# A change to a kernel

A Trainium2 kernel in raw Bass. Each change is traced through the code before it is run; then its result is given, and at the end why.

## The inputs

From the reference program:

~~~python
kernel_name = 'mk_gps_d2_gnn_r32_a1f4c3'
~~~

The reference program's inputs, by name, type and shape:

~~~text
x: float32 [3125, 256]
src: int32 [53125]
dst: int32 [53125]
L0_gnn_eps_down: float32 []
L0_gnn_W1_down: float32 [256, 64]
L0_gnn_lng_down: float32 [64]
L0_gnn_lnb_down: float32 [64]
L0_gnn_W2_down: float32 [64, 256]
L0_gnn_eps_up: float32 []
L0_gnn_W1_up: float32 [256, 64]
L0_gnn_lng_up: float32 [64]
L0_gnn_lnb_up: float32 [64]
L0_gnn_W2_up: float32 [64, 256]
L0_gnn_ln1_g: float32 [256]
L0_gnn_ln1_b: float32 [256]
L0_gnn_ln2_g: float32 [256]
L0_gnn_ln2_b: float32 [256]
L0_gnn_dir_emb: float32 [2, 256]
L0_mix_Wqkv: float32 [768, 256]
L0_mix_ln1_g: float32 [256]
L0_mix_ln1_b: float32 [256]
L0_mix_W1: float32 [256, 256]
L0_mix_b1: float32 [256]
L0_mix_W2: float32 [256, 256]
L0_mix_b2: float32 [256]
L0_mix_ln2_g: float32 [256]
L0_mix_ln2_b: float32 [256]
L0_ffn_gamma: float32 [256]
L0_ffn_beta: float32 [256]
L0_ffn_Wr: float32 [256, 8]
L0_ffn_br: float32 [8]
L0_ffn_W1: float32 [8, 256, 512]
L0_ffn_b1: float32 [8, 512]
L0_ffn_W2: float32 [8, 512, 256]
L0_ffn_b2: float32 [8, 256]
L1_gnn_W1: float32 [256, 256]
L1_gnn_b1: float32 [256]
L1_gnn_W2: float32 [256, 256]
L1_gnn_att_src: float32 [256]
L1_gnn_att_dst: float32 [256]
L1_gnn_b2: float32 [256]
L1_mix_Wq: float32 [256, 256]
L1_mix_Wkv: float32 [512, 256]
L1_mix_Wproj: float32 [256, 256]
L1_mix_bproj: float32 [256]
L1_ffn_gate_w: float32 [256, 16]
L1_ffn_gate_b: float32 [16]
L1_ffn_w1: float32 [16, 256, 512]
L1_ffn_w2: float32 [16, 256, 512]
L1_ffn_w3: float32 [16, 512, 256]
~~~

## The kernel

This version passes the check below. Parts that the changes do not touch are left out, as marked.

~~~python
from contextlib import ExitStack
import concourse.bass as bass
from concourse import mybir
F32 = mybir.dt.float32
F32R = mybir.dt.float32r
BF16 = mybir.dt.bfloat16
F16 = mybir.dt.float16
I32 = mybir.dt.int32
ALU = mybir.AluOpType
ACT = mybir.ActivationFunctionType
AX = mybir.AxisListType
NODES = 3125
EDGES = 53125
C = 256
KC = C // 128
ROWS = 125
TILES = NODES // ROWS
GROUP = 5
GROUPS = TILES // GROUP
# ... lines 20 to 34 left out
START = 4
# ... lines 36 to 42 left out
def rows_dma(eng, out, in_, sem):
    eng.dma_start(out[0:DMA_ROWS], in_[0:DMA_ROWS]).then_inc(sem, 16)
    eng.dma_start(out[DMA_ROWS:ROWS], in_[DMA_ROWS:ROWS]).then_inc(sem, 16)
# ... lines 46 to 58 left out
        for sem in self.sems[self.stage % 2][:count]:
# ... lines 60 to 65 left out
    def sb(self, name, shape, dt=F32):
        return self.stack.enter_context(self.nc.sbuf_tensor(f"{self.stage}_{name}", list(shape), dt))
    def ps(self, name, shape=(128, 512), dt=F32):
        return self.stack.enter_context(self.nc.psum_tensor(f"{self.stage}_{name}", list(shape), dt))
    def sem(self, name):
        assert name not in self.signals
        self.signals[name] = self.unused.pop(0)
        return self.signals[name]
    def block(self, **how):
        return self.stack.enter_context(self.nc.Block(**how))
def carry(eng, tick):
    eng.nop().then_inc(tick, 1)
def layer_norm_stats(dve, nc, src, stats, mv, var_eps, n):
# ... lines 79 to 81 left out
    for u in range(n):
        nc.vector.bn_aggr(mv[:, u, :], stats[:, u, :])
    dve.drain()
    return nc.vector.tensor_scalar(var_eps[:], mv[:, :, 1], LN_EPS, None, ALU.add)
def layer_norm_affine(dve, nc, src, out, mv, std, rstd, std_ready, value, gain, shift):
    for u in range(GROUP):
        nc.vector.scalar_tensor_tensor(out(u), src(u), mv[:, u, 0:1], gain, ALU.subtract, ALU.mult)
# ... lines 89 to 92 left out
        last = nc.vector.scalar_tensor_tensor(out(u), out(u), rstd[:, u:u + 1], shift, ALU.mult, ALU.add)
# ... lines 94 to 106 left out
def transpose_group(nc, K, rows, banks):
    for k in range(KC):
        for u in range(GROUP):
            out = banks[k][:, u * ROWS:(u + 1) * ROWS] if u < 4 else banks[2][:, k * ROWS:(k + 1) * ROWS]
            last = nc.tensor.transpose(out, rows[:, u, k * 128:(k + 1) * 128], K.ident_f[0:ROWS, 0:ROWS])
    return last
# ... lines 113 to 116 left out
        last = nc.scalar.activation(dst[:, k, 4 * ROWS:GROWS], banks[2][:, k * ROWS:(k + 1) * ROWS], fn, **more)
# ... lines 118 to 139 left out
def after_first(eng, body):
    with eng.Fori(0, GROUPS // 2) as i:
# ... lines 142 to 163 left out
def pair_rows(K, sp, g, sem):
    tiles = slice(g * GROUP, (g + 1) * GROUP)
    view = K.pair[0:2 * NODES].rearrange("(n t p) c -> n p t c", n=2, p=ROWS)
    rows_dma(sp, K.XN[:, tiles, :], view[0, :, tiles, :], sem)
    rows_dma(sp, K.Y[:, tiles, :], view[1, :, tiles, :], sem)
def front(nc, K, stage, w_y, y_width, w_kv, w_q, y_scale, x_from=None, x_landed=None, next_sems=0, edges=None):
    with ExitStack() as st:
# ... lines 171 to 174 left out
        stats, mv = m.sb("stats", (ROWS, GROUP, 6)), m.sb("mv", (ROWS, GROUP, 2))
# ... lines 176 to 182 left out
        ps_t = [m.ps(f"ps_t{i}") for i in range(3)]
# ... lines 184 to 189 left out
        t_done, xt_ready, y_done, y_used, kv_done, kv_read, kv_exp, key_ready, key_used = (
            m.sem(n) for n in ("t_done", "xt_ready", "y_done", "y_used", "kv_done", "kv_read", "kv_exp",
# ... lines 192 to 200 left out
        def _(sp):
            def rows(g):
# ... lines 203 to 205 left out
                if x_from is not None:
                    rows_dma(sp, K.X[:, tiles, :],
# ... lines 208 to 223 left out
            for g in range(2, GROUPS):
                rows(g)
            if x_from is None:
                sp.wait_ge(var_ready, 1 + START)
                for n, group in enumerate((1, 2, 3)):
                    sp.wait_ge(x_added, group * 2 + START)
                    rows_dma(sp, K.tiles_in[n], K.adj[n:n + 1].rearrange("t p n -> (t p) n"), tile_in[n])
# ... lines 231 to 236 left out
        def _(dve):
# ... lines 238 to 245 left out
            def statistics(g, b):
# ... lines 247 to 255 left out
                layer_norm_stats(dve, nc, lambda u: K.X[:, g * GROUP + u, :], stats, mv, var_eps,
                                 GROUP).then_inc(var_ready, 1)
            def normalise(g, b):
# ... lines 259 to 261 left out
                dve.wait_ge(t_done, g + START)
                if edges is not None:
                    dve.wait_ge(xn_saved, g + START)
                for u in range(GROUP):
                    last = nc.vector.tensor_scalar(xn[:, u, :], K.X[:, g * GROUP + u, :], mv[:, u, 0:1],
# ... lines 267 to 275 left out
            def group(g, b, then):
# ... lines 277 to 313 left out
                if isinstance(g, int) and g == GROUPS - 1:
# ... lines 315 to 320 left out
            if edges is None:
                overlapped(dve, GROUPS, (statistics, normalise), group)
            else:
                statistics(0, 0)
                normalise(0, 0)
                for g in range(GROUPS - 1):
                    group(g, g % 2, lambda k: (statistics, normalise)[k](g + 1, (g + 1) % 2))
                group(GROUPS - 1, 0, lambda k: None)
        @block.gpsimd
        def _(pool):
# ... lines 331 to 340 left out
            if edges is not None:
                edges.numbers()
                for g in range(GROUPS):
                    save(g)
                    if g == GROUPS - 2:
                        edges.spread_spans(pool)
            else:
                for g in range(1, GROUPS):
                    add(g, g % 2)
        @block.scalar
        def _(act):
# ... lines 352 to 357 left out
            def transposed(g, b):
                act.wait_ge(t_done, g + 1 + START)
                copy_transposed(nc, xt[b], ps_t).then_inc(xt_ready, 1)
            def group(g, b, then):
# ... lines 362 to 377 left out
                for dst, fn in ((e_q, ACT.Exp), (r_q, ACT.Relu)):
                    last = copy_transposed(nc, dst, ps_t, fn)
                last.then_inc(q_read, 1)
            overlapped(act, GROUPS, (root, transposed), group)
        @block.tensor
        def _(pe):
# ... lines 384 to 392 left out
            def transposes(g, b):
                pe.wait_ge(xn_ready, g + 1 + START)
                pe.wait_ge(q_read, g + START)
                transpose_group(nc, K, xn, ps_t).then_inc(t_done, 1)
            def transposed(g, b):
                pe.wait_ge(xt_ready, g + 1 + START)
            def group(g, b, then):
# ... lines 400 to 417 left out
                for h in range(KC):
                    if h == 1:
                        key_value_sum(g, GROUP - 1)
                        if isinstance(g, int) and g == GROUPS - 1:
                            zero_bank(nc, K, acc, KC * 129, start=False).then_inc(sum_done, 1)
                    last = matmul_group(nc, ps_t, h, lambda k: wq[:, k, h * 128:(h + 1) * 128], xt[b])
                last.then_inc(q_done, 1)
            overlapped(pe, GROUPS, (transposes, transposed), group)
class MixDown:
    def __init__(self, nc, stack, D):
        def sb(name, shape):
            return stack.enter_context(nc.sbuf_tensor("md_" + name, list(shape), F32))
# ... lines 430 to 439 left out
    def load(self, sp, sem):
# ... lines 441 to 452 left out
        for n, row in enumerate((D[mix + "ln1_g"], D[mix + "ln2_g"], D[gnn + "ln1_g"])):
            sp.dma_start(self.wide[:, n, :], row.partition_broadcast(ROWS)).then_inc(sem, 16)
        sp.dma_start(self.flat[:], D[mix + "shift_rows"]).then_inc(sem, 16)
def mix_and_down(nc, K, D):
    W, N = K.md, (TILES + 1) // 2
    WIDE = 2 * ROWS
    with ExitStack() as st:
# ... lines 460 to 468 left out
        row, zr = ([m.sb(f"{n}{i}", (ROWS, 2, C)) for i in range(3)] for n in ("row", "zr"))
        den = m.sb("den", (ROWS, 2, KC, HPB))
        stats, mv = m.sb("stats", (ROWS, 2, 6)), m.sb("mv", (ROWS, 2, 2))
# ... lines 472 to 493 left out
        def _(sp):
            for i in range(EARLY):
                if i == 2:
                    sp.wait_ge(att_done, N + START)
                rows_dma(sp, K.adj_in[i], K.adj_t[i:i + 1].rearrange("t p n -> (t p) n"), first_in[i])
# ... lines 499 to 501 left out
        def _(dve):
# ... lines 503 to 507 left out
            def moments(s, n, src, which):
# ... lines 509 to 512 left out
                for u in range(n):
                    v.bn_aggr(mv[:, u, :], stats[:, u, :])
                dve.drain()
                v.tensor_scalar(neg[which][:, s % 4, 0:n], mv[:, 0:n, 0], -1.0, None, ALU.mult)
                v.tensor_scalar(var[which][:, s % 4, 0:n], mv[:, 0:n, 1], LN_EPS, None,
# ... lines 518 to 557 left out
            for s in range(-3, N + 6):
# ... lines 559 to 570 left out
                if live(s):
                    dve.wait_ge(row_done, s + 1 + START)
                    moments(s, tiles(s)[1], row[s % 3], ROW)
# ... lines 574 to 578 left out
        def _(act):
# ... lines 580 to 626 left out
            def rectified(s):
# ... lines 628 to 631 left out
                nc.scalar.activation(row[s % 3][:, 0:n, :], ps_w[0:ROWS, 0:n * C].rearrange("p (u c) -> p u c", c=C),
                                     ACT.Relu).then_inc(row_done, 1)
            def rectified(s):
# ... lines 635 to 638 left out
                nc.scalar.activation(row[s % 3][:, 0:n, :], ps_w[0:ROWS, 0:n * C].rearrange("p (u c) -> p u c", c=C),
                                     ACT.Relu).then_inc(row_done, 1)
            def rows(s):
# ... lines 642 to 644 left out
                normalise(s, zr[s % 3], row[s % 3], ROW, zr_done)
# ... lines 646 to 819 left out
class Edges:
    def __init__(self, nc, stack, banks):
        def sb(name, shape, dt=F32):
            return stack.enter_context(nc.sbuf_tensor("edges_" + name, list(shape), dt))
# ... lines 824 to 838 left out
        self.ends, self.row = sb("ends", (1, 2, WINS)), sb("row", (1, 2, WINS))
# ... lines 840 to 912 left out
    def chunks(self, dve):
        v, row, table, most = self.nc.vector, self.row, self.table, self.most_chunks
        v.tensor_scalar(row[:, 0, :], self.ends[:, 1, :], -1.0, float(CHUNK_ROWS), ALU.mult, ALU.add)
        dve.drain()
        v.tensor_scalar(row[:, 0, :], row[:, 0, :], float(CHUNKS), None, ALU.min)
        dve.drain()
        v.tensor_tensor(row[:, 1, :], self.ends[:, 0, :], row[:, 0, :], ALU.subtract)
        v.tensor_copy(table[:, 0:WINS], row[:, 0, :])
        dve.drain()
        v.tensor_reduce(most[:], row[:, 1, :], AX.X, ALU.max)
# ... lines 923 to 927 left out
def build_adjacency(nc, K, D):
    with ExitStack() as st:
# ... lines 930 to 940 left out
        ps_t = [m.ps(f"ps_t{i}", (128, 1024), BF16) for i in range(3)]
# ... lines 942 to 948 left out
        weights_in = m.sem("weights_in")
        more_ready, more_used = ([m.sem(n + str(i)) for i in range(2)] for n in ("more_ready", "more_used"))
        keyed, one_ready, win_done, win_read, t_done, t_read, stored, t_stored, tile_used = (
            m.sem(n) for n in ("keyed", "one_ready", "win_done", "win_read", "t_done", "t_read",
# ... lines 953 to 955 left out
        def _(sp):
            K.md.load(sp, weights_in)
            def store(t, b):
                sp.wait_ge(win_read, t * WPT + WPT + START)
                rows_dma(sp, K.adj[bass.ds(t, 1)].rearrange("t p n -> (t p) n"),
                         adj[b][:].rearrange("p t d -> p (t d)"), stored)
            def store_turned(t, b):
                sp.wait_ge(t_read, t + 1 + START)
                rows_dma(sp, K.adj_t[bass.ds(t, 1)].rearrange("t p n -> (t p) n"), adj_t[b][:], t_stored)
# ... lines 965 to 984 left out
            sp.wait_ge(weights_in, K.md.LOADS * 16 + START)
# ... lines 986 to 1022 left out
        def _(act):
# ... lines 1024 to 1043 left out
            def turned_copy(t, b, n):
                if n == 0:
                    act.wait_ge(t_done, t * 2 + 1 + START)
                    act.wait_ge(turn_used, t + 1 + START)
                nc.scalar.activation(
                    adj_t[b][:, n * 8 * ROWS:(n + 1) * 8 * ROWS].rearrange("p (u s) -> p u s", s=ROWS),
                    ps_t[n][0:ROWS, 0:8 * 128].rearrange("p (u s) -> p u s", s=128)[:, :, 0:ROWS],
# ... lines 1051 to 1055 left out
            def last_copy(t, b):
                act.wait_ge(t_done, t * 2 + 2 + START)
                nc.scalar.activation(adj_t[b][:, 24 * ROWS:NODES], ps_t[0][0:ROWS, 0:ROWS], ACT.Copy).then_inc(t_read, 1)
# ... lines 1059 to 1081 left out
        def _(pe):
# ... lines 1083 to 1104 left out
            def turn(t, b):
                pe.wait_ge(win_read, t * WPT + WPT + START)
                pe.wait_ge(t_read, t + START)
                for s in range(24):
                    last = nc.tensor.transpose(ps_t[s // 8][0:ROWS, (s % 8) * 128:(s % 8) * 128 + ROWS],
                                               adj[b][:, s, :], K.ident_b[0:ROWS, 0:ROWS])
                last.then_inc(t_done, 1)
# ... lines 1112 to 1117 left out
            def turn_last(t, b):
                pe.wait_ge(turned, t * 3 + 1 + START)
                nc.tensor.transpose(ps_t[0][0:ROWS, 0:ROWS], adj[b][:, 24, :],
                                    K.ident_b[0:ROWS, 0:ROWS]).then_inc(t_done, 1)
# ... lines 1122 to 1138 left out
def load_tiles(sp, buffers, source, arrived, used, loaded=False):
    def load(t, c):
        rows_dma(sp, buffers[c], source[bass.ds(t, 1)].rearrange("t p n -> (t p) n"), arrived[c])
# ... lines 1142 to 1160 left out
        def sb(name, shape):
            return stack.enter_context(nc.sbuf_tensor("gu_" + name, list(shape), F32))
# ... lines 1163 to 1177 left out
def gin_up(nc, K):
# ... lines 1179 to 1181 left out
    with ExitStack() as st:
# ... lines 1183 to 1196 left out
        def _(sp):
            def load(t):
                rows_dma(sp, adj_t[t % RING], K.adj_t[t:t + 1].rearrange("t p n -> (t p) n"), arrived[t % RING])
# ... lines 1200 to 1247 left out
        def _(dve):
# ... lines 1249 to 1251 left out
            for t in range(TILES):
# ... lines 1253 to 1263 left out
                if 14 <= t < 14 + 2 * GROUPS:
# ... lines 1265 to 1300 left out
class Slots:
    def __init__(self, nc, m, K, X, banks, hots):
        self.nc, self.K, self.X = nc, K, X
# ... lines 1304 to 1324 left out
        nc, X, L0 = self.nc, self.X, self.X.layer == 0
# ... lines 1326 to 1335 left out
    def count(self, pe):
        nc, K, X = self.nc, self.K, self.X
# ... lines 1338 to 1351 left out
        two_by_two(pe, GROUPS, place)
        zero_bank(nc, K, self.ps_r, 2 * S, start=False).then_inc(self.rows_found, 1)
    def find(self, dve):
        nc, K, X, L0 = self.nc, self.K, self.X, self.X.layer == 0
# ... lines 1356 to 1440 left out
        with dve.Fori(1, GROUPS // 2) as i:
            hots(i * 2, 0, i)
            hots(i * 2 + 1, 1, i)
        hots(GROUPS - 1, 0, GROUPS // 2)
        dve.wait_ge(self.rows_found, 1 + START)
        at, empty, to, from_ = (place_f[:, i, :] for i in range(4))
# ... lines 1447 to 1463 left out
def settle(nc, K, D, X):
    W, E, N = K.gu, X.n, (TILES + 1) // 2
    WIDE = 2 * ROWS
    with ExitStack() as st:
        m = Memory(nc, st, "settle", K.banks)
        wr, bias = m.sb("wr", (128, KC, E)), m.sb("bias", (ROWS, E))
        hid, row, zr, z = ([m.sb(f"{n}{i}", (ROWS, 2, w)) for i in range(3)]
                           for n, w in (("hid", 64), ("row", C), ("zr", C), ("z", C)))
# ... lines 1472 to 1475 left out
        mv = m.sb("mv", (ROWS, 4, 3, 2, 2))
# ... lines 1477 to 1483 left out
        ps_w, ps_t = ([m.ps(f"{n}{i}") for i in range(2)] for n in ("ps_w", "ps_t"))
# ... lines 1485 to 1496 left out
        w_in, weights_in, cols_in = (m.sem(n) for n in ("w_in", "weights_in", "cols_in"))
        stored = [m.sem(f"stored{i}") for i in range(3)]
        zh_done, turned, hid_t_done, w_done, w_used, zr_done, scaled, added, z_done, t_done, xt_done, l_done, l_used = (
            m.sem(n) for n in ("zh_done", "turned", "hid_t_done", "w_done", "w_used", "zr_done", "scaled", "added",
                               "z_done", "t_done", "xt_done", "l_done", "l_used"))
# ... lines 1502 to 1511 left out
        def _(sp):
# ... lines 1513 to 1516 left out
            for e in range(X.ring):
                X.load(sp, D, e, e, weights_in)
            for s in range(N):
                t, n = tiles(s)
                sp.wait_ge(z_done, s + 1 + START)
                rows_dma(sp, K.rows_dram[t:t + n].rearrange("t p c -> p t c"), z[s % 3][:, 0:n, :], stored[s % 3])
            sp.wait_ge(w_in, 32 + START)
            sp.wait_ge(cols_in, 32 + START)
            sp.wait_ge(weights_in, X.ring * X.parts * 16 + START)
# ... lines 1526 to 1528 left out
        def _(dve):
            v = nc.vector
            def moments(s, step, src, which):
# ... lines 1532 to 1535 left out
                for u in range(n):
                    last = v.bn_aggr(mv[:, step % 4, which, u, :], stats[:, u, :])
# ... lines 1538 to 1546 left out
            def rows(s, step):
# ... lines 1548 to 1551 left out
                v.tensor_tensor(row[s % 3][:, 0:n, :], ps_w[s % 2][0:ROWS, 0:n * C].rearrange("p (u c) -> p u c", c=C),
                                K.X1[:, t:t + n, :], ALU.add).then_inc(w_used, 1)
                dve.drain()
                v.tensor_scalar(row[s % 3][:, 0:n, :], row[s % 3][:, 0:n, :], 0.0, None, ALU.max)
                dve.drain()
                return moments(s, step, lambda u: row[s % 3][:, u, :], ROW)
# ... lines 1558 to 1573 left out
            def shifts(step):
# ... lines 1575 to 1584 left out
                v.scalar_tensor_tensor(shift[:, at], mv[:, at, :, :, 0], -1.0, rstd[:, at], ALU.mult,
                                       ALU.mult).then_inc(shift_ready, 1)
            v.memset(mv[:], 0.0)
# ... lines 1588 to 1618 left out
        def _(act):
# ... lines 1620 to 1633 left out
            def turned_rows(s):
                wide = tiles(s)[1] * ROWS
                act.wait_ge(t_done, s + 1 + START)
                if s >= 2:
                    act.wait_ge(l_done, s - 1 + START)
                for k in range(KC):
                    last = nc.scalar.activation(xt[s % 2][:, k, 0:wide], ps_t[s % 2][:, k * WIDE:k * WIDE + wide],
# ... lines 1641 to 1647 left out
            def rows(s, step):
                if s >= 3:
                    act.wait_ge(added, s - 2 + START)
                normalise(s, step, zr[s % 3], lambda u: row[s % 3][:, u, :], ROW, zr_done)
            def out(s, step):
                if s >= 3:
                    act.wait_ge(t_done, s - 2 + START)
# ... lines 1655 to 1657 left out
            def roots(step):
                at = step % 4
                act.wait_ge(mv_ready, step + 1 + START)
                nc.scalar.activation(std[:, at, OUT, :], mv[:, at, OUT, :, 1], ACT.Sqrt, bias=guards[:, 1:2],
                                     scale=1.0 + LN_EPS)
                nc.scalar.activation(std[:, at, HID:OUT, :], mv[:, at, HID:OUT, :, 1], ACT.Sqrt,
# ... lines 1664 to 1679 left out
                if live(s - 7):
                    out(s - 7, s)
            act.wait_ge(gap_ready, 1 + START)
            nc.scalar.activation(grown[:], gap[:], ACT.Exp).then_inc(grown_ready, 1)
        @block.gpsimd
        def _(pool):
            p = nc.gpsimd
            p.memset(guards[:, 0:1], LN_EPS)
            p.memset(guards[:, 1:2], LN_EPS * LN_EPS).then_inc(guards_made, 1)
            def gain(s):
                n = tiles(s)[1]
                pool.wait_ge(zr_done, s + 1 + START)
                p.tensor_tensor(zr[s % 3][:, 0:n, :], zr[s % 3][:, 0:n, :],
                                W.wide[:, 0, :].unsqueeze(1).broadcast_to([ROWS, n, C]), ALU.mult).then_inc(scaled, 1)
            def add(s):
                t, n = tiles(s)
                pool.wait_ge(scaled, s + 1 + START)
                p.tensor_tensor(K.X[:, t:t + n, :], K.X[:, t:t + n, :], zr[s % 3][:, 0:n, :], ALU.add).then_inc(added, 1)
            for s in range(N + 9):
                if live(s - 5):
                    gain(s - 5)
                    add(s - 5)
                if s == 8:
                    slots.number(pool)
                    K.banks.arm(pool, EXPERTS_SEMS)
        @block.tensor
        def _(pe):
            def turn(s):
                pe.wait_ge(zh_done, s + 1 + START)
                if s >= 1:
                    pe.wait_ge(hid_t_done, s + START)
                for u in range(tiles(s)[1]):
                    last = nc.tensor.transpose(ps_h[0:64, u * ROWS:(u + 1) * ROWS], zh[s % 2][:, u, :],
                                               K.ident_f[0:ROWS, 0:ROWS])
                last.then_inc(turned, 1)
            def rows(s):
                t, n = tiles(s)
                pe.wait_ge(hid_t_done, s + 1 + START)
                if s >= 2:
                    pe.wait_ge(w_used, s - 1 + START)
                for u in range(n):
                    last = nc.tensor.matmul(ps_w[s % 2][0:ROWS, u * C:(u + 1) * C],
                                            hid_t[s % 2][:, u * ROWS:(u + 1) * ROWS], W.w2[:], start=True, stop=True)
                last.then_inc(w_done, 1)
            def turn_rows(s):
                pe.wait_ge(z_done, s + 1 + START)
                if s >= 2:
                    pe.wait_ge(xt_done, s - 1 + START)
                for k in range(KC):
                    for u in range(tiles(s)[1]):
                        last = nc.tensor.transpose(ps_t[s % 2][:, k * WIDE + u * ROWS:k * WIDE + (u + 1) * ROWS],
                                                   z[s % 3][:, u, k * 128:(k + 1) * 128], K.ident_f[0:ROWS, 0:ROWS])
                last.then_inc(t_done, 1)
            def logits(s):
                n = tiles(s)[1]
                pe.wait_ge(xt_done, s + 1 + START)
                if s >= 2:
                    pe.wait_ge(l_used, s - 1 + START)
                for u in range(n):
                    for k in range(KC):
                        last = nc.tensor.matmul(ps_l[s % 2][0:ROWS, u * E:(u + 1) * E],
                                                xt[s % 2][:, k, u * ROWS:(u + 1) * ROWS], wr[:, k, :],
                                                start=(k == 0), stop=(k == KC - 1))
                last.then_inc(l_done, 1)
            pe.wait_ge(w_in, 32 + START)
            for s in range(N + 9):
                if live(s - 2):
                    rows(s - 2)
                if live(s - 8):
                    logits(s - 8)
                if live(s - 1):
                    turn(s - 1)
                if live(s - 7):
                    turn_rows(s - 7)
            slots.count(pe)
def route(nc, K, D, X, sums):
    E = X.n
    with ExitStack() as st:
        m = Memory(nc, st, "route1", K.banks)
        wr = m.sb("wr", (128, KC, E))
# ... lines 1760 to 1766 stand in the diff
        at_f = m.sb("at_f", (ROWS, TILES, 8))
        gap, grown, denom = (m.sb(n, (ROWS, TILES)) for n in ("gap", "grown", "denom"))
        ps_t = [m.ps(f"ps_t{i}") for i in range(3)]
        ps_l = [m.ps(f"ps_l{i}") for i in range(2)]
        slots = Slots(nc, m, K, X, [m.ps(n) for n in ("ps_p", "ps_s", "ps_r")], hot_buffers(m, X))
        pick, gate = slots.pick, slots.gate
# ... lines 1773 to 1780 stand in the diff
            sp.dma_start(wr[:], D["L1_ffn_gate_w"].rearrange("(k p) o -> p k o", p=128)).then_inc(w_in, 16)
            sp.dma_start(bias[:], D["L1_ffn_gate_b"].partition_broadcast(ROWS)).then_inc(w_in, 16)
            def weights(e):
                X.load(sp, D, e, e, weights_in)
            shares = [X.ring * n // (GROUPS + 1) for n in range(GROUPS + 2)]
            for e in range(shares[1]):
                weights(e)
            sp.dma_start(sums[NODES:NODES + ROWS], K.X[:, 0, :]).then_inc(kept, 16)
# ... lines 1789 to 1801 stand in the diff
        @block.gpsimd
        def _(pool):
            slots.number(pool)
            K.banks.arm(pool, EXPERTS_SEMS)
        @block.vector
        def _(dve):
            v = nc.vector
            def prepare(g):
                layer_norm_stats(dve, nc, lambda u: K.X[:, g * GROUP + u, :], stats, mv, var_eps,
                                 GROUP).then_inc(var_ready, 1)
# ... lines 1812 to 1822 stand in the diff
                lo = g * GROUP
                dve.wait_ge(l_done, g + 1 + START)
                v.tensor_tensor(logit[:, lo:lo + GROUP, :],
                                ps_l[g % 2][0:ROWS, 0:GROUP * E].rearrange("p (u e) -> p u e", e=E),
                                bias[:].unsqueeze(1).broadcast_to([ROWS, GROUP, E]), ALU.add).then_inc(l_used, 1)
                dve.drain()
                for t in range(lo, lo + GROUP):
                    v.max(top[:, t, :], logit[:, t, :])
                dve.drain()
                for t in range(lo, lo + GROUP):
                    v.max_index(top_at[:, t, :], top[:, t, :], logit[:, t, :])
            prepare(0)
            prepare(1)
            dve.wait_ge(w_in, 32 + START)
            for g in range(GROUPS):
                if g + 2 < GROUPS:
                    prepare(g + 2)
                choose(g)
            v.tensor_tensor(gap[:], top[:, :, 1], top[:, :, 0], ALU.subtract).then_inc(gap_ready, 1)
            dve.drain()
            v.tensor_copy(at_f[:], top_at[:])
            dve.drain()
            for n in range(2):
                v.tensor_tensor(pick[:, :, n, :], K.number_f[0:ROWS, 0:E].unsqueeze(1).broadcast_to([ROWS, TILES, E]),
                                at_f[:, :, n:n + 1].broadcast_to([ROWS, TILES, E]), ALU.is_equal)
            dve.wait_ge(grown_ready, 1 + START)
            v.tensor_scalar(denom[:], grown[:], 1.0, None, ALU.add)
            dve.drain()
            v.reciprocal(denom[:], denom[:])
            dve.drain()
            v.tensor_copy(gate[:, :, 0], denom[:])
            v.tensor_tensor(gate[:, :, 1], grown[:], denom[:], ALU.mult)
            dve.drain()
            slots.find(dve)
        @block.scalar
        def _(act):
            def root(g):
                act.wait_ge(var_ready, g + 1 + START)
                nc.scalar.activation(std[:], var_eps[:], ACT.Sqrt).then_inc(std_ready, 1)
            def columns(g):
                act.wait_ge(t_done, g + 1 + START)
                if g >= 2:
                    act.wait_ge(l_done, g - 1 + START)
                copy_transposed(nc, xt[g % 2], ps_t).then_inc(xt_ready, 1)
            root(0)
            root(1)
            for g in range(GROUPS):
                columns(g)
                if g + 2 < GROUPS:
                    root(g + 2)
            act.wait_ge(gap_ready, 1 + START)
            nc.scalar.activation(grown[:], gap[:], ACT.Exp).then_inc(grown_ready, 1)
        @block.tensor
        def _(pe):
            pe.wait_ge(w_in, 32 + START)
# ... lines 1878 to 1884 stand in the diff
                    pe.wait_ge(l_used, g - 1 + START)
                for u in range(GROUP):
                    for k in range(KC):
                        last = nc.tensor.matmul(ps_l[g % 2][0:ROWS, u * E:(u + 1) * E],
                                                xt[g % 2][:, k, u * ROWS:(u + 1) * ROWS], wr[:, k, :],
                                                start=(k == 0), stop=(k == KC - 1))
                last.then_inc(l_done, 1)
            turn(0)
            for g in range(GROUPS):
                if g + 1 < GROUPS:
                    turn(g + 1)
                logits(g)
            slots.count(pe)
def in_steps(eng, count, first, step):
    first()
    with eng.Fori(0, count // 8 - 1) as i:
        for r in range(8):
            step(i * 8 + r, r, i)
    for r in range(8):
        step(count - 8 + r, r, count // 8 - 1)
def is_tile(t, X):
    return not isinstance(t, int) or t < X.slot_tiles
def experts(nc, K, D, X, sums, next_sems, landed_x=None):
    L0, H = X.layer == 0, X.hidden
    HB = H // 128
    with ExitStack() as st:
        m = Memory(nc, st, f"experts{X.layer}", K.banks)
        rows = [m.sb(f"rows{i}", (128, C)) for i in range(8)]
        xt = [m.sb(f"xt{i}", (128, KC, 128)) for i in range(2)]
        ups = [[m.sb(f"up{n}_{i}", (128, X.up_width)) for n in range(len(X.ups))] for i in range(2)]
        downs = [m.sb(f"down{i}", (128, X.down_width)) for i in range(2)]
        gate = [m.sb(f"gate{i}", (128, HB * 128)) for i in range(2)]
        hid = [m.sb(f"hid{i}", (128, HB * 128)) for i in range(2)]
        out = [m.sb(f"out{i}", (128, C)) for i in range(4)]
        ps_t = [m.ps(f"ps_t{i}") for i in range(2)]
        ps_h = [[m.ps(f"ps_h{n}_{i}") for n in range(len(X.ups))] for i in range(2)]
        ps_o = [m.ps(f"ps_o{i}") for i in range(2)]
        rows_in, scattered = X.rows_in, X.scattered
        weights_in = [m.sem(f"weights_in{i}") for i in range(2)]
        turned, xt_ready, h_done, h_ready, hid_ready, o_done, o_used, out_ready, out_free = (
            m.sem(n) for n in ("turned", "xt_ready", "h_done", "h_ready", "hid_ready", "o_done", "o_used", "out_ready",
                               "out_free"))
        landed, up_copied, down_copied = (m.sem(n) for n in ("landed", "up_copied", "down_copied"))
        tick = m.sem("tick")
        block = m.block(no_gpsimd_drain=True)
        def place_of(eng, t):
            return eng.value_load(K.place[:, bass.ds(t, 1)], min_val=0, max_val=X.ring - 1)
        @block.sync
        def _(sp):
            for e in range(X.ring, X.n):
                end = sp.value_load(K.ends[:, e - X.ring:e - X.ring + 1], min_val=0, max_val=X.slot_tiles)
                sp.wait_ge(up_copied, end + START)
                carry(sp, tick)
                sp.wait_ge(down_copied, end + START)
                carry(sp, tick)
                X.load(sp, D, e, e - X.ring, weights_in[e % 2])
                if e > X.ring:
                    sp.wait_ge(weights_in[(e - 1) % 2], ((e - 1 - X.ring) // 2 + 1) * X.parts * 16 + START)
                    sp.nop().then_inc(landed, 1)
            if X.n > X.ring:
                sp.wait_ge(weights_in[(X.n - 1) % 2], (X.n - X.ring) // 2 * X.parts * 16 + START)
                sp.nop().then_inc(landed, 1)
            if landed_x is not None:
                for b in range(4):
                    sp.wait_ge(scattered[b], X.slot_tiles // 4 * 16)
                pair_rows(K, sp, 0, landed_x)
        @block.gpsimd
        def _(pool):
            table = K.rows_dram.rearrange("t p c -> (t p) c")
            def gather(t):
                if t >= 8:
                    pool.wait_ge(turned, t - 7 + START)
                    carry(pool, tick)
                nc.gpsimd.indirect_dma_start(
                    out=rows[t % 8][:], out_offset=None, in_=table,
                    in_offset=bass.IndirectOffsetOnAxis(ap=K.slot_src[:, t:t + 1], axis=0)).then_inc(rows_in[t % 8], 16)
            def scatter(t):
                pool.wait_ge(out_ready, t + 1 + START)
                carry(pool, tick)
                nc.gpsimd.indirect_dma_start(
# ... lines 1965 to 1980 left out
        def _(pe):
            def turn(t, r, i):
                pe.wait_ge(rows_in[r % 8], (i + r // 8 + 1) * 16)
                for k in range(KC):
                    last = nc.tensor.transpose(ps_t[r % 2][:, k * 128:(k + 1) * 128], rows[r % 8][:, k * 128:(k + 1) * 128],
# ... lines 1986 to 2020 left out
        def _(act):
            def move(t, r):
                if not L0:
                    act.wait_ge(turned, t + 1 + START)
                    nc.scalar.activation(xt[r % 2][:].rearrange("p k s -> p (k s)"), ps_t[r % 2][:, 0:C],
# ... lines 2026 to 2064 left out
        def _(dve):
# ... lines 2066 to 2098 left out
            def move(t, r):
                if L0:
                    dve.wait_ge(turned, t + 1 + START)
                    for k in range(KC):
                        last = nc.vector.tensor_scalar(xt[r % 2][:, k, :], ps_t[r % 2][:, k * 128:(k + 1) * 128],
# ... lines 2104 to 2122 left out
def middle(nc, K, D):
    half = 13
    PIECES = 5
    with ExitStack() as st:
# ... lines 2127 to 2133 left out
        att, row = ([m.sb(f"{n}{i}", (ROWS, C)) for i in range(2)] for n in ("att", "row"))
# ... lines 2135 to 2145 left out
        row_ready, row_turned, xt_ready, y_done, y_used, src_done, src_read, wide_ready = (
            m.sem(n) for n in ("row_ready", "row_turned", "xt_ready", "y_done", "y_used", "src_done", "src_read",
# ... lines 2148 to 2155 left out
        def _(sp):
# ... lines 2157 to 2159 left out
            rows_dma(sp, K.tiles_in[3], K.adj[3:4].rearrange("t p n -> (t p) n"), arrived[3])
# ... lines 2161 to 2163 left out
            for t in range(4, TILES):
                sp.wait_ge(widened, (t - 3) * PIECES + START)
                rows_dma(sp, K.tiles_in[t % 4], K.adj[t:t + 1].rearrange("t p n -> (t p) n"), arrived[t % 4])
            for c in range(4):
                last = max(t for t in range(TILES) if t % 4 == c)
                sp.wait_ge(widened, (last + 1) * PIECES + START)
                rows_dma(sp, K.cnt[c], K.adj_t[c:c + 1].rearrange("t p n -> (t p) n"), count_in[c])
# ... lines 2171 to 2211 left out
        def _(pe):
# ... lines 2213 to 2237 left out
            def turn_row(t):
                pe.wait_ge(row_ready, t + 1 + START)
                if t >= 1:
                    pe.wait_ge(xt_ready, t + START)
                for k in range(KC):
                    last = nc.tensor.transpose(ps_xt[:, k * ROWS:(k + 1) * ROWS], row[t % 2][:, k * 128:(k + 1) * 128],
# ... lines 2244 to 2284 left out
        def _(dve):
# ... lines 2286 to 2318 left out
            for i in range(TILES + 2):
# ... lines 2320 to 2339 left out
                if live(n):
                    if n >= 2:
                        dve.wait_ge(row_turned, n - 1 + START)
                    v.tensor_scalar(row[n % 2][:], acc[:], 0.0, None, ALU.max).then_inc(row_ready, 1)
# ... lines 2344 to 2347 left out
                if 1 <= i <= GROUPS:
# ... lines 2349 to 2352 left out
def gat(nc, K, D):
    quads = [(a, min(a + 4, TILES)) for a in range(0, TILES, 4)]
    NQ = len(quads)
    with ExitStack() as st:
# ... lines 2357 to 2365 left out
        ps_t = [m.ps(f"ps_t{i}") for i in range(4)]
        ps_o = [m.ps(f"ps_o{i}") for i in range(2)]
        arrived = [m.sem(f"in{i}") for i in range(4)]
        b_in, scored, first_exp, exped, weighed, t_done, t_read, o_done, o_used = (
            m.sem(n) for n in ("b_in", "scored", "first_exp", "exped", "weighed", "t_done",
# ... lines 2371 to 2474 left out
        def _(act):
            def exponentials(t, b):
                act.wait_ge(scored, t + 1 + START)
                if not isinstance(t, int) or t >= 2:
                    act.wait_ge(t_done, (t - 1) * NQ + START)
# ... lines 2480 to 2483 left out
            def move(t):
                for n, (a, z) in enumerate(quads):
                    act.wait_ge(t_done, t * NQ + n + 1 + START)
                    nc.scalar.activation(prob_t[:, a * ROWS:z * ROWS], ps_t[n % 4][0:ROWS, 0:(z - a) * ROWS],
# ... lines 2488 to 2500 left out
        def _(pe):
            def tile(t, b, i):
                pe.wait_ge(weighed, t + 1 + START)
                for n, (a, z) in enumerate(quads):
                    pe.wait_ge(t_read, t * NQ + max(n - 3, 0) + START)
                    for s in range(a, z):
                        last = nc.tensor.transpose(ps_t[n % 4][0:ROWS, (s - a) * ROWS:(s - a + 1) * ROWS],
                                                   prob[b][:, s * ROWS:(s + 1) * ROWS], K.ident_f[0:ROWS, 0:ROWS])
                    last.then_inc(t_done, 1)
# ... lines 2510 to 2519 left out
def program(nc, D, result):
    X0, X1 = Experts(0), Experts(1)
    slots = 128 * max(X0.slot_tiles, X1.slot_tiles)
    K = Kept()
    K.D = D
    K.adj = nc.dram_tensor("adjacency", (TILES, ROWS, TILES * ROWS), BF16).ap()
    K.adj_t = nc.dram_tensor("adjacency_t", (TILES, ROWS, NODES), BF16).ap()
    K.rows_dram = nc.dram_tensor("expert_rows", (TILES, ROWS, C), F32).ap()
    K.pair = nc.dram_tensor("pair", (2 * NODES + 128, C), F32).ap()
    K.banks = Banks(nc)
    for n, X in enumerate((X0, X1)):
        X.rows_in, X.scattered = K.banks.zero[12 * n:12 * n + 8], K.banks.zero[12 * n + 8:12 * n + 12]
    with ExitStack() as all_:
        def sb(stack, name, shape, dt=F32):
            return stack.enter_context(nc.sbuf_tensor(name, list(shape), dt))
        K.X = sb(all_, "X", (ROWS, TILES, C))
        K.ident_f, K.ident_b = sb(all_, "ident_f", (128, 128)), sb(all_, "ident_b", (128, 128), BF16)
        K.number_row, K.number_f = sb(all_, "number_row", (128, 128), F16), sb(all_, "number_f", (128, 128))
        K.zeros, K.ones = sb(all_, "zeros", (1, 512)), sb(all_, "ones", (128, 128))
        K.DEG, K.DINV, K.AT_DST = (sb(all_, n, (ROWS, TILES)) for n in ("DEG", "DINV", "AT_DST"))
        K.slot_gate = sb(all_, "slot_gate", (128, slots // 128))
        K.slot_src, K.slot_dst = (sb(all_, n, (128, slots // 128), I32) for n in ("slot_src", "slot_dst"))
        K.place, K.loads, K.ends = (sb(all_, n, (1, 64), I32) for n in ("place", "loads", "ends"))
        K.kv = sb(all_, "kv", (128, KC, KVW))
        constants(nc, K)
        K.ffn_cols = sb(all_, "ffn_cols", (128, 2, KC))
# ... lines 2546 to 2628 left out
~~~

## The check

Each version is built for the chip and then run in the instruction-level simulator with its race detector on. The run must end, and the outputs must be finite and agree with the reference within bounds. A version can fail by a data race, a semaphore race, a deadlock, NaN or inf, wrong values, a read of memory that it has not written, or a refusal by the build. The simulator fills memory that was never written with NaN and refuses most reads of bytes that still belong to an earlier tile.

## Change 1, to the kernel above

~~~diff
--- before.py
+++ after.py
@@ -1760,7 +1760,7 @@
         bias = m.sb("bias", (ROWS, E))
         stats, mv = m.sb("stats", (ROWS, GROUP, 6)), m.sb("mv", (ROWS, GROUP, 2))
         var_eps, std, rstd = (m.sb(n, (ROWS, GROUP)) for n in ("var_eps", "std", "rstd"))
-        row = [m.sb(f"row{i}", (ROWS, GROUP, C)) for i in range(2)]
+        row = [m.sb(f"row{i}", (ROWS, GROUP, C)) for i in range(4)]
         xt = [m.sb(f"xt{i}", (128, KC, GROWS)) for i in range(2)]
         logit = m.sb("logit", (ROWS, TILES, E))
         top, top_at = m.sb("top", (ROWS, TILES, 8)), m.sb("top_at", (ROWS, TILES, 8), mybir.dt.uint32)
@@ -1773,8 +1773,7 @@
         w_in, var_ready, std_ready, row_ready, saved, t_done, xt_ready, l_done, l_used, gap_ready, grown_ready = (
             m.sem(n) for n in ("w_in", "var_ready", "std_ready", "row_ready", "saved", "t_done", "xt_ready",
                                "l_done", "l_used", "gap_ready", "grown_ready"))
-        weights_in, kept = m.sem("weights_in"), m.sem("kept")
-        tick = m.sem("tick")
+        weights_in, kept, first_saved = m.sem("weights_in"), m.sem("kept"), m.sem("first_saved")
         block = m.block()
         @block.sync
         def _(sp):
@@ -1789,13 +1788,14 @@
             sp.dma_start(sums[NODES + ROWS:NODES + 128], K.X[0:128 - ROWS, 0, :]).then_inc(kept, 16)
             for g in range(GROUPS):
                 tiles = slice(g * GROUP, (g + 1) * GROUP)
+                sp.wait_ge(row_ready, g + 1 + START)
+                rows_dma(sp, K.rows_dram[g * GROUP:(g + 1) * GROUP].rearrange("t p c -> p t c"), row[g % 4],
+                         saved if g else first_saved)
                 rows_dma(sp, sums[0:NODES].rearrange("(t p) c -> p t c", p=ROWS)[:, tiles, :], K.X[:, tiles, :], kept)
-                sp.wait_ge(row_ready, g + 1 + START)
-                rows_dma(sp, K.rows_dram[g * GROUP:(g + 1) * GROUP].rearrange("t p c -> p t c"), row[g % 2], saved)
                 for e in range(shares[g + 1], shares[g + 2]):
                     weights(e)
-                sp.wait_ge(saved, g * 32 + 32 + START)
-                carry(sp, tick)
+            sp.wait_ge(first_saved, 32 + START)
+            sp.wait_ge(saved, (GROUPS - 1) * 32 + START)
             sp.wait_ge(w_in, 32 + START)
             sp.wait_ge(weights_in, X.ring * X.parts * 16 + START)
             sp.wait_ge(kept, 32 + GROUPS * 32 + START)
@@ -1812,11 +1812,11 @@
                 dve.wait_ge(std_ready, g + 1 + START)
                 v.reciprocal(rstd[:], std[:])
                 dve.drain()
-                if g >= 2:
-                    dve.wait_ge(t_done, g - 1 + START)
-                    dve.wait_ge(saved, (g - 1) * 32 + START)
+                if g >= 4:
+                    dve.wait_ge(t_done, g - 3 + START)
+                    dve.wait_ge(first_saved, 32 + START)
                 for u in range(GROUP):
-                    last = v.tensor_scalar(row[g % 2][:, u, :], K.X[:, g * GROUP + u, :], mv[:, u, 0:1],
+                    last = v.tensor_scalar(row[g % 4][:, u, :], K.X[:, g * GROUP + u, :], mv[:, u, 0:1],
                                            rstd[:, u:u + 1], ALU.subtract, ALU.mult)
                 last.then_inc(row_ready, 1)
             def choose(g):
@@ -1878,7 +1878,7 @@
             def turn(g):
                 pe.wait_ge(row_ready, g + 1 + START)
                 pe.wait_ge(xt_ready, g + START)
-                transpose_group(nc, K, row[g % 2], ps_t).then_inc(t_done, 1)
+                transpose_group(nc, K, row[g % 4], ps_t).then_inc(t_done, 1)
             def logits(g):
                 pe.wait_ge(xt_ready, g + 1 + START)
                 if g >= 2:
~~~

### Trace

1. The hunks in order.
 a. `row` grows from `range(2)` to `range(4)`, each (ROWS, GROUP, C) fp32.
 b. Semaphore `tick` goes and `first_saved` comes.
 c. On sync, the wait on `row_ready` and the store of `row[g % 4]` into `K.rows_dram` move ahead of the store of `K.X` into `sums`. Group 0 signals `first_saved`, the others `saved`. The per-group wait on `saved` and `carry(sp, tick)` go. Two waits are added at the end.
 d. On Vector, the guard becomes `g >= 4`, with waits on `t_done` at `g - 3` and on `first_saved` at 32, and the write goes to `row[g % 4]`.
 e. On Tensor, `transpose_group` reads `row[g % 4]`.

2. Indices. GROUPS = 25 / 5 = 5, so g runs 0 to 4 and the slots are 0, 1, 2, 3, 0. Writer (`row[g % 4][:, u, :]`), transposer and storing DMA all use `g % 4`. Only slot 0 is used twice, by groups 0 and 4. No use with `% 2` of `row` is left in `route`; `xt[g % 2]` and `ps_l[g % 2]` are other buffers, with guards not in the diff.

3. Does Vector overwrite slot 0 too early? At g = 4 it waits `t_done >= 1 + START` and `first_saved >= 32 + START`. `turn(0)` gives the first increment of `t_done` on its last transpose. The Trainium skill's TensorE page states that matmuls start and complete in program order, and a transpose is a matmul there, so all ten reads of slot 0 by group 0 are over. The tensor reader is closed by the value 1.

4. The other reader of slot 0 is the store of group 0. `rows_dma` issues two DMAs, partitions 0 to DMA_ROWS and the rest, each with `.then_inc(sem, 16)`. With `saved if g else first_saved`, g = 0 chooses `first_saved`, so it gets exactly 16 + 16 = 32 and nothing else. Could another DMA fill part of that count? The Trainium skill's DMA page warns that two DMAs in flight on one semaphore let an intermediate value pass early. Here 32 is the full total of the two DMAs concerned, and groups 1 to 4 increment another semaphore. The wait means both halves are complete.

5. Groups 2 and 3 lose the old waits on `t_done` and `saved`. Those protected slots 0 and 1 from reuse; now group 2 writes slot 2 and group 3 writes slot 3, each for the first time. Did the lost waits also order something else? They stood between `dve.drain()` after `v.reciprocal(rstd[:], std[:])` and the `tensor_scalar` loop. `var_eps` is rewritten by Vector for g + 1 only after `std_ready >= g + 1` was waited for, so Scalar has finished reading it. `std` is rewritten by `root(g + 1)` after `var_ready >= g + 2`, which Vector raises later than the drained reciprocal. `mv`, `stats` and `rstd` are written and read by Vector alone here, and the drain before `tensor_scalar` remains. Nothing else hung on these waits.

6. Reads of the new slots: does anything read slot 2 or 3 unwritten? Sync waits `row_ready >= g + 1 + START` before the store and Tensor waits for the same before `transpose_group`. The last of the five `tensor_scalar` writes carries the increment. For g = 3 both wait for the fourth. For g = 4 they wait for 5, which follows the second filling of slot 0. All ROWS partitions, five tiles and 256 columns are written, so the read is covered.

7. `saved` now collects groups 1 to 4 without waits between: 4 * 32 = 128. Is any wait left that sees an intermediate value? In the block only `sp.wait_ge(saved, (GROUPS - 1) * 32 + START)` reads it, at the full 128. DMAs completing out of order cannot meet that early. `kept` receives 16 + 16 + 5 * 32 and is waited at `32 + GROUPS * 32 + START`; the move does not alter that count. `first_saved` is waited for by Vector and by sync, at its one final value. No increment follows either wait on its semaphore in this stage.

8. `carry` and `tick`: `carry` is a `nop` incrementing `tick`. Both the definition and the sole use in `route` go, and the printed pool, Scalar, Tensor and Vector programs name no `tick`. Total semaphores drawn from `unused` remain equal: one out, one in. Its baseline of START comes from the same bank mechanism; those lines are partly left out, but the number of names drawn is unchanged.

9. Deadlock, run by hand. Vector does prepare 0 and 1 after roots 0 and 1. Tensor turns 0; Scalar does columns 0 and root 2; Vector does prepare 2. Tensor turns 1, does logits 0 and turns 2 once `row_ready` is 3 and `xt_ready` is 2; Vector does choose 0. Scalar does columns 1 and root 3; Vector does prepare 3 and choose 1 after logits 1. Columns 2 needs `t_done` 3 and `l_done` 1, both available, then root 4 runs and prepare 4 starts. Its wait on `first_saved` needs sync to have passed `row_ready >= 1`, reached in prepare 0. Sync's later waits for row 2, 3 and 4 come after the group 0 store, so no cycle forms. Tensor's turn 3 needs only row 3 and is not held by prepare 4.

10. DRAM. The stores to `K.rows_dram` cover tiles 5g to 5g + 4, disjoint between groups. The stores to `sums` cover the same tile ranges below row NODES, and the two extra stores lie from NODES on. `K.X` is only read in the printed `route`. With several stores now in flight there is no shared byte. The final waits on `first_saved`, `saved` and `kept` hold the stage until every row has landed for the gather in `experts`.

11. Space. Each `row` takes 5 * 256 * 4 = 5120 bytes per partition, so growth is 10240 bytes. `Slots`, `hot_buffers` and the weight ring are left out in part, so a total cannot be formed. A fifth slot is not taken, and nothing printed shows an overrun. PSUM is unchanged. The new tiles have the old shape and dtype, legal for the same operands.

12. Weighing: no ordering hole, count mismatch or cycle was found. The riskiest access is Vector's write of slot 0 at g = 4, closed by `dve.wait_ge(first_saved, 32 + START)` together with `t_done` at 1. The remaining uncertainty is the SBUF total. The forecast is a pass.

Verdict before the run: it passes the check (chance of passing: 88 in 100).

### Result

The version passed the check. It also gave the right result on a Trainium2 chip.

## Why change 1 passed

A near version failed with a semaphore race:

~~~text
SemaphoreRace: DVE (I-14542) waits for semaphore $163 signal163 >= 36, which can be met by SP (I-14321) (incremented it to 20), SP (I-14322) (incremented it to 36) and also by SP (I-14348) (incremented it to 116), SP (I-14349) (incremented it to 132): on hardware the wait may pass after either.
~~~

From that version to this one:

~~~diff
--- before.py
+++ after.py
@@ -1774,5 +1774,5 @@
             m.sem(n) for n in ("w_in", "var_ready", "std_ready", "row_ready", "saved", "t_done", "xt_ready",
                                "l_done", "l_used", "gap_ready", "grown_ready"))
-        weights_in, kept = m.sem("weights_in"), m.sem("kept")
+        weights_in, kept, first_saved = m.sem("weights_in"), m.sem("kept"), m.sem("first_saved")
         block = m.block()
         @block.sync
@@ -1790,9 +1790,11 @@
                 tiles = slice(g * GROUP, (g + 1) * GROUP)
                 sp.wait_ge(row_ready, g + 1 + START)
-                rows_dma(sp, K.rows_dram[g * GROUP:(g + 1) * GROUP].rearrange("t p c -> p t c"), row[g % 4], saved)
+                rows_dma(sp, K.rows_dram[g * GROUP:(g + 1) * GROUP].rearrange("t p c -> p t c"), row[g % 4],
+                         saved if g else first_saved)
                 rows_dma(sp, sums[0:NODES].rearrange("(t p) c -> p t c", p=ROWS)[:, tiles, :], K.X[:, tiles, :], kept)
                 for e in range(shares[g + 1], shares[g + 2]):
                     weights(e)
-            sp.wait_ge(saved, GROUPS * 32 + START)
+            sp.wait_ge(first_saved, 32 + START)
+            sp.wait_ge(saved, (GROUPS - 1) * 32 + START)
             sp.wait_ge(w_in, 32 + START)
             sp.wait_ge(weights_in, X.ring * X.parts * 16 + START)
@@ -1813,5 +1815,5 @@
                 if g >= 4:
                     dve.wait_ge(t_done, g - 3 + START)
-                    dve.wait_ge(saved, (g - 3) * 32 + START)
+                    dve.wait_ge(first_saved, 32 + START)
                 for u in range(GROUP):
                     last = v.tensor_scalar(row[g % 4][:, u, :], K.X[:, g * GROUP + u, :], mv[:, u, 0:1],
~~~

The place that could most easily have broken is the second filling of slot 0. At g = 4 Vector writes `row[g % 4]` while the store of group 0 may still be reading it, and the per-group wait on sync that used to space the stores is gone. Two lines keep it right: `saved if g else first_saved` gives group 0's two DMAs a semaphore of their own, and `dve.wait_ge(first_saved, 32 + START)` asks for all they can give, so it means both halves have been read and have landed.

The near version sent all stores to `saved` and waited at g = 4 for `(g - 3) * 32 + START` = 36. The message shows SP increments to 20 and 36, and later ones to 116 and 132 on the same semaphore. With START = 4 these fit the first group's pair (4 + 16, 4 + 32) and likely the fourth group's (4 + 7 * 16, 4 + 8 * 16). With several groups in flight, completions of later stores can fill the count before group 0's have finished.

The rule comes from the message, and the DMA page of the Trainium skill states the same: DMAs in flight that share a semaphore make an intermediate value ambiguous. In the old kernel `sp.wait_ge(saved, g * 32 + 32 + START)` after each group protected the shared semaphore.

The trace in hindsight. The forecast was right. Step 4 decided it, naming the shared-semaphore hazard and counting 16 + 16 = 32 on `first_saved`; step 7 found the remaining wait on `saved` at the full 4 * 32 = 128. Step 3's value holds: at g = 4 `t_done` needs 1 + START.

Step 9 is loose in two places. `root(g)` waits for `var_ready`, which `prepare(g)` itself raises before it waits for `std_ready`, so each prepare starts before its root and ends after it; the step has prepares 0 and 1 after their roots, and root 4 running before prepare 4 starts. Turn 3 also needs `xt_ready` at 3, not only row 3. Neither slip makes a cycle, so the step's conclusion holds.

Steps 8 and 11 rested partly on left-out lines: the semaphore bank and the SBUF total. The pass settles both doubts, since the growth of 2 * 5120 = 10240 bytes built and ran. The chip run gave the right result too.

To carry over. When per-group waits on sync are removed so that several DMA stores are in flight, check each remaining wait on their semaphore: it must ask for the full total, or every increment it does not count must be ordered after the wait or after the increments it counts, or the awaited store needs its own semaphore.
